# A change to a kernel

A Trainium2 kernel in raw Bass. Each change is traced through the code before it is run; then its result is given, and at the end why.

## The inputs

From the reference program:

~~~python
kernel_name = 'mk_hybrid_d2_jaxref_r8_256fc8'
~~~

The reference program's inputs, by name, type and shape:

~~~text
L0_attn_a_x: float32 [2, 1024, 128]
L0_attn_a_w_in: float32 [384, 128]
L0_attn_a_w_out: float32 [128, 128]
L0_attn_b_norm1_w: float32 [128]
L0_attn_b_norm2_w: float32 [128]
L0_attn_b_g_wq: float32 [128, 128]
L0_attn_b_g_kv_down: float32 [128, 32]
L0_attn_b_g_k_up: float32 [32, 32]
L0_attn_b_g_v_up: float32 [32, 32]
L0_attn_b_g_wo: float32 [128, 128]
L0_attn_b_l_wq: float32 [128, 128]
L0_attn_b_l_wk: float32 [128, 32]
L0_attn_b_l_wv: float32 [128, 32]
L0_attn_b_l_wo: float32 [128, 128]
L0_ffn_w_freq_real: float32 [128, 128]
L0_ffn_w_freq_imag: float32 [128, 128]
L0_ffn_bias: float32 [128]
L1_attn_a_W: float32 [128, 128]
L1_attn_a_b: float32 [128]
L1_attn_b_sf_w: float32 [128, 128]
L1_attn_b_sf_b: float32 [128]
L1_attn_b_mask: float32 [128, 128]
L1_attn_b_wq: float32 [128, 128]
L1_attn_b_bq: float32 [128]
L1_attn_b_wk: float32 [128, 128]
L1_attn_b_bk: float32 [128]
L1_attn_b_wv: float32 [128, 128]
L1_attn_b_bv: float32 [128]
L1_attn_b_wo: float32 [128, 128]
L1_attn_b_bo: float32 [128]
L1_attn_b_ff1_w: float32 [512, 128]
L1_attn_b_ff1_b: float32 [512]
L1_attn_b_ff2_w: float32 [128, 512]
L1_attn_b_ff2_b: float32 [128]
L1_attn_b_g1: float32 [128]
L1_attn_b_b1: float32 [128]
L1_attn_b_g2: float32 [128]
L1_attn_b_b2: float32 [128]
L1_attn_b_g3: float32 [128]
L1_attn_b_b3: float32 [128]
L1_ffn_input_ids: int32 [2, 64]
L1_ffn_gate_w: float32 [16, 128]
L1_ffn_gate_b: float32 [16]
L1_ffn_w13: float32 [16, 128, 128]
L1_ffn_w2: float32 [16, 128, 64]
L1_ffn_w13_s: float32 [128, 128]
L1_ffn_w2_s: float32 [128, 64]
~~~

## The kernel

This version passes the check below. Parts that the changes do not touch are left out, as marked.

~~~python
from contextlib import ExitStack
import numpy as np
import concourse.bass as bass
from concourse import mybir
F32 = mybir.dt.float32
BF16 = mybir.dt.bfloat16
BF16_NP = mybir.dt.np(BF16)
ALU = mybir.AluOpType
ACT = mybir.ActivationFunctionType
AX = mybir.AxisListType
B, S, E = 2, 1024, 128
T = B * S
CH = 512
NC = T // CH
# ... lines 15 to 18 left out
G = 4
# ... lines 20 to 24 left out
SL = S + PAD
# ... lines 26 to 36 left out
AW, AG, AL, AR = 0, 1, 2, 3
# ... lines 38 to 41 left out
RECIP_OF = {AW: R_AW, AG: R_AG, AL: R_AL, AR: R_AR}
WCOLS = [
    ("a_wq", 128), ("a_wk", 128), ("a_wv", 128), ("a_wo", 128),
    ("g_wq", 128), ("g_wqr", 128), ("g_wo", 128), ("g_kvd", 128), ("g_kup", 32), ("g_kupr", 32), ("g_vup", 32),
# ... lines 46 to 53 left out
CCOLS = [("dft_c", 128), ("dft_s", 128), ("dft_ns", 128), ("idft_c", 128), ("idft_ns", 128), ("ident", 128),
         ("center", 128), ("mean", 128), ("ones", 128), ("head_q", 128), ("head_k", 32), ("offdiag", 128),
# ... lines 56 to 64 left out
WAT, WN = columns(WCOLS)
CAT, CN = columns(CCOLS)
BAT, BN = columns(BCOLS)
VAT = {name: i for i, name in enumerate(VCOLS)}
def build(nc, xt, wp, vp, cp, bp, rope_q, rope_k, bias_q, bias_k, out):
    ctx = ExitStack()
    with ctx:
        def sb(name, shape, dt):
            return ctx.enter_context(nc.sbuf_tensor(name, shape, dt))
        def sem(name):
            return ctx.enter_context(nc.semaphore(name))
# ... lines 76 to 78 left out
        wsb = sb("wsb", [P, WN], F32)
        vsb = sb("vsb", [P, len(VCOLS)], F32)
        csb = sb("csb", [P, CN], F32)
# ... lines 82 to 87 left out
        nsq = sb("nsq", [P, NC, CH], F32)
# ... lines 89 to 94 left out
        stf = sb("stf", [P, B * G * (S + SL) // 2], F32)
        work = sb("work", [P, 16 * CH], F32)
        qst = stf[:, 0:B * G * S // 2].bitcast(BF16).rearrange("p (b g s) -> p b g s", b=B, g=G)
        kst = stf[:, B * G * S // 2:].bitcast(BF16).rearrange("p (b g s) -> p b g s", b=B, g=G)
        oev = aux[:, 0:4 * CH].rearrange("p (b s) -> p b s", b=B)
        vg = aux[:, 4 * CH:6 * CH].rearrange("p (b t g v) -> p b t g v", b=B, t=KT, g=G)
        prob = work[:].rearrange("p (s g w) -> p s g w", s=2, g=G)
        wbf = work[:, 0:12 * CH].bitcast(BF16).rearrange("p (t b i s) -> p t b i s", t=2, b=B, i=3)
        qf = work[:, 12 * CH:14 * CH].rearrange("p (m s) -> p m s", m=2)
        rem = work[:, 14 * CH:16 * CH].rearrange("p (m s) -> p m s", m=2)
        rope_t = aux[:].rearrange("p (m k s) -> p m k s", m=2, k=3)
        ot = nsq[:].rearrange("p c s -> p (c s)")
        dt_ = nrr[:].rearrange("p c s -> p (c s)")
        rcp = work[:, 0:12 * CH].rearrange("p (k c s) -> p k c s", k=3, c=NC)
        xtr = stf[:, 0:T]
        zr = stf[:, T:2 * T].rearrange("p (t d) -> p t d", t=B * KT)
        dacc = stf[:, 2 * T:3 * T]
        dloc = stf[:, 3 * T:4 * T]
        comb = stf[:, 0:T // 2].bitcast(BF16)
        moe = work[:, 0:12 * CH].rearrange("p (k m s) -> p k m s", k=6, m=2)
        rt = stf[:, T:T + 2048]
        cparts = stf[:, 2 * T:2 * T + 768].bitcast(BF16).rearrange("p (t i e) -> p t i e", i=3, e=32)
        shared = work[:, 12 * CH:14 * CH].rearrange("p (m s) -> p m s", m=2)
        ffh = work[:, 0:8 * CH].rearrange("p (m k s) -> p m k s", m=2, k=4)
        ps = ctx.enter_context(nc.psum_tensor("ps", [P, 8, CH], F32))
        def bank(i):
            return ps[:, i, :]
        def two(i):
            return ps[:, i:i + 2, :].rearrange("p a s -> p (a s)")
        def w_(name, rows=P):
            a, b = WAT[name]
            return wsb[0:rows, a:b]
        def c_(name, rows=P):
            a, b = CAT[name]
            return csb[0:rows, a:b]
        def b_(name):
            a, b = BAT[name]
            return bsb[:, a:b]
        def v_(name, rows=P):
            return vsb[0:rows, VAT[name]:VAT[name] + 1]
        def ch(t, c):
            return t[:, c * CH:(c + 1) * CH]
        scr_q = nc.dram_tensor("scr_q", (B, NG, 3, D, G * S), BF16, kind="Internal").ap()
        scr_k = nc.dram_tensor("scr_k", (B, NG, 3, D, G * SL), BF16, kind="Internal").ap()
# ... lines 139 to 144 stand in the diff
        s_set = sem("memory_set")
        s_zero = sem("stack_rows_zeroed")
        s_fa = sem("fourier_a")
        s_fb = sem("fourier_b")
        n_cen = sem("norm_centered")
        n_sq = sem("norm_squared")
        n_var = sem("norm_variance")
        n_ln = sem("norm_log")
        n_r = sem("norm_factor")
        n_half = sem("norm_scaled")
        n_z = sem("norm_done")
        s_lin = sem("layer_out")
        s_res = sem("residual_done")
        s_mid = sem("residual_mid")
        p_mm = sem("proj_in_psum")
        p_t = sem("rope_products")
        p_rot = sem("rope_sum")
        p_sq = sem("head_squares")
        p_var = sem("head_variance")
        p_ln = sem("head_log")
        p_r = sem("head_factor")
        p_f = sem("proj_float")
        p_fn = sem("proj_normed")
# ... lines 168 to 172 left out
        p_vf = sem("values_copied")
# ... lines 174 to 245 left out
                (h, z, "ln", "g3", "b3", (s_res, U_AR)),
                (x, z, "ln", None, None, (s_res, U_FF)),
            ][n]
        N_OF = {AW: 0, AG: 3, AL: 4, AR: 10}
        def wait_source(eng, n, c):
            s, k = nrm(n)[5]
            eng.wait_ge(s, 16 * NC if k is None else 4 * k + c + 1)
        def outputs(u, c):
            return 4 * (u - (u > U_LOC)) + c + 1
        def spread_bank(c, j):
            return 4 + (c + 1 + (c + j) % 2) % 4
        ROUTE_STEPS = 16
        def pieces(step, g):
            if step < 4:
                return [(step, P * step, P * step, CH), (step, CH, CH, S)]
            if step == 4:
                return [(5, 5 * P, 0, 3 * P), (7, 7 * P, 3 * P, 4 * P), (4, 4 * P, CH, S)]
            return [(6, 6 * P, 2 * P * g, 2 * P * g + 2 * P)]
        LAG = (1, 2, 2, 1)
        MAX_AFTER = (2, 2, 2, 2, 2, 2, 2, 2)
        STEPS = 6
        UNITS = 5 * G + 1
        @block.sync
# ... lines 269 to 280 stand in the diff
            def store_parts(a, b):
                for i in range(3):
                    for t in range(2):
                        rows = KVH * D if t and GQA[a] else P
                        dst = scr_q if t == 0 else (scr_kg if GQA[a] else scr_k)
                        done = 8 * a + 2 * (CB * b + CB - 1) + t + 1
                        sp.wait_ge([p_1, p_2, p_3][i], done)
                        if dst is scr_kg:
                            to = dst[b, :, i].rearrange("g d s -> d g s")[:, :, PAD:SL]
                        else:
                            to = dst[b, :, i].rearrange("g d (h s) -> g (d h) s", h=G)
                            if t:
                                to = to[:, :, PAD:SL]
                        sp.dma_start(to, wbf[0:rows, t, b, i]).then_inc(s_scr[b], 16)
                sp.wait_ge(s_scr[b], 16 * 6 * (a + 1))
            def load_q(a, g, b):
                q = A[a]
                parts = scr_q[b, bass.ds(g, 1)].rearrange("g i d s -> (g i) d s")
                for i in range(3):
                    sp.dma_start(qst[3 * D * i:3 * D * (i + 1), b].rearrange("p h s -> p (h s)"),
                                 parts[i:i + 1].broadcast_to([3, D, G * S])).then_inc(q["stack"][b], 16)
                if a == AW:
                    sp.dma_start(qst[ROWS:ROWS + XROWS, b], bias_q[:, bass.ds(G * g, G), :])\
                      .then_inc(q["stack"][b], 16)
            def load_k(a, g, b):
                q = A[a]
                nh = 1 if GQA[a] else G
                parts = (scr_kg if GQA[a] else scr_k)[b, bass.ds(g, 1)].rearrange("g j d s -> g (j d) s")
                sp.dma_start(kst[0:ROWS, b, 0:nh, :].rearrange("p h s -> p (h s)"),
                             parts.broadcast_to([3, 3 * D, nh * SL])).then_inc(q["stack"][b], 16)
                if a == AW:
                    sp.dma_start(kst[ROWS:ROWS + XROWS, b], bias_k[:, bass.ds(G * g, G), :])\
                      .then_inc(q["stack"][b], 16)
            def load_max(g, b):
                sp.wait_ge(w_n, 4 * (2 * g + b + 1))
                for i in range(3):
                    r = ROWS + XROWS - 3 + i
                    sp.dma_start(qst[r:r + 1, b].rearrange("p g s -> p (g s)"), mxp[:, b, i, :]).then_inc(w_l[b], 16)
            def store_out(a, g, b, last):
                q = A[a]
                sp.wait_ge(q["oev"][b], g + 2)
                if last:
                    for k, t in ((1, dt_), (0, ot)):
                        for g4 in range(G):
                            to = D * (G * g + g4)
                            sp.dma_start(t[to:to + D, b * S:(b + 1) * S],
                                         oev[32 * g4 + k * D:32 * g4 + (k + 1) * D, b, :])\
                              .then_inc((s_ol if k == 0 else s_dl)[b], 16)
                    return
                sp.dma_start(scr_o[bass.ds(g, 1), :, b * S:(b + 1) * S].rearrange("g p s -> (g p) s"),
                             oev[:, b, :]).then_inc(q["st"][b], 16)
            def attention(a):
                q = A[a]
# ... lines 334 to 340 stand in the diff
                    load_k(a, 0, b)
                if a == AW:
                    load_max(0, 0)
                def body(g, last):
                    for b in range(B):
                        if not last:
                            if a in (AW, AL):
                                sp.wait_ge(q["unit"][1], 8 * g + 4 * b + 4)
# ... lines 349 to 358 stand in the diff
                for b in range(B):
                    sp.wait_ge(q["st"][b], 16 * NG)
                    for k, t in ((1, dt_), (0, ot)):
                        src = scr_o[0:NG - 1].rearrange("g (q r) s -> (g q) r s", q=G)
                        sp.dma_start(t[0:G * D * (NG - 1), b * S:(b + 1) * S],
# ... lines 364 to 370 stand in the diff
                         zeros[:, 0:2 * PAD]).then_inc(s_pad, 16)
            sp.wait_ge(s_pad, 32)
            attention(AW)
            rope_load(0)
            attention(AG)
            sp.wait_ge(p_t, 8)
            rope_load(1)
            attention(AL)
            attention(AR)
            for c in range(NC):
                sp.wait_ge(s_res, 4 * U_M1 + c + 1)
                sp.dma_start(out[:, c * CH:(c + 1) * CH], ch(x, c)).then_inc(s_out, 16)
            sp.wait_ge(s_out, 16 * NC)
        @block.gpsimd
        def _(pool):
            def rest_of(a):
                def third(m):
                    k = 8 * a + m
                    c, t = m // 2, m % 2
                    r = KVH * D if t and GQA[a] else P
                    pool.wait_ge(p_2, k + 1)
                    part = wbf[0:r, t, c // CB, :, (c % CB) * CH:(c % CB + 1) * CH]
                    nc.gpsimd.tensor_tensor(part[:, 2], rem[0:r, t], part[:, 1], ALU.subtract).then_inc(p_3, 1)
# ... lines 394 to 400 left out
                            pool.wait_ge(p_r1, k - 1)
                        nc.gpsimd.tensor_tensor(qf[0:r, t], rope_t[0:r, t, 0], rope_t[0:r, t, 2], ALU.mult)\
                            .then_inc(p_fn, 1)
                    if m >= LAG[a]:
                        third(m - LAG[a])
            def group_values(a):
                q = A[a]
                pool.wait_ge(p_vf, 4 * (a + 1))
                pool.wait_ge(p_3, 8 * (a + 1))
                nvh, nh = (1, 1) if GQA[a] else (G, G)
                with pool.Fori(0, NG) as g:
                    for b in range(B):
                        pool.wait_ge(q["oev"][b], g + 1)
                        nc.gpsimd.tensor_copy(vg[:, b, :, 0:nh, :],
                                              vf[:, b * KT:(b + 1) * KT, bass.ds(nvh * g, nvh), :])\
                            .then_inc(q["vg"][b], 1)
            def reciprocal(i):
                for c in range(NC):
                    d = ch(dloc if i == R_LOC else dt_, c)
                    pool.wait_ge(d_0, 4 * i + c + 1)
                    nc.gpsimd.tensor_tensor(rcp[:, 1, c], d, rcp[:, 0, c], ALU.mult).then_inc(d_u, 1)
            def attention(a):
# ... lines 423 to 429 stand in the diff
            def moe_layer(i):
                pool.wait_ge(s_res, 4 * (U_LOC, U_AR)[i] + 4)
                nc.gpsimd.memset(cparts, 0.0).then_inc(m_z, 1)
                pool.wait_ge(m_z, 2 * i + 1)
                nc.gpsimd.memset(comb[96:P, :], 0.0).then_inc(m_z, 1)
                pool.wait_ge(m_z, 2 * i + 2)
                for c in range(NC + 1):
                    k = NC * i + c
                    if c < NC:
                        pool.wait_ge(e_a, k + 1)
                        if c >= 2:
                            pool.wait_ge(e_y, k - 1)
                            pool.wait_ge(e_x, k - 1)
                        nc.gpsimd.tensor_tensor(moe[0:INTER, 5, c % 2], moe[0:INTER, 3, c % 2],
                                                moe[0:INTER, 4, c % 2], ALU.mult).then_inc(e_m, 1)
                    if c:
                        pool.wait_ge(e_m, min(k + 1, NC * i + NC))
# ... lines 447 to 456 stand in the diff
                pool.wait_ge(l_e, v + 1)
                nc.gpsimd.tensor_tensor(blk, blk, c_("offdiag"), ALU.mult).then_inc(l_p, 1)
            reciprocal(R_LOC)
            moe_layer(0)
            attention(AR)
            moe_layer(1)
        @block.scalar
        def _(act):
            def norm(n):
                src, _, kind, _, _, _ = nrm(n)
                for c in range(NC):
                    i = 4 * n + c
                    if kind == "ln":
                        act.wait_ge(n_cen, i + 1 - 4 * (n > 3) - 4 * (n > 4))
                        nc.scalar.activation(nsq[:, c], bank(c), ACT.Square).then_inc(n_sq, 1)
                    else:
                        wait_source(act, n, c)
                        nc.scalar.activation(nsq[:, c], ch(src, c), ACT.Square).then_inc(n_sq, 1)
                e = eps[:, 0:1] if kind == "ln" else eps[:, 1:2]
                for c in range(NC):
                    i = 4 * n + c
                    act.wait_ge(n_var, i + 1)
                    nc.scalar.activation(nrr[:, c], bank(4 + c), ACT.Ln, bias=e).then_inc(n_ln, 1)
                    act.wait_ge(n_ln, i + 1)
                    nc.scalar.activation(nrr[:, c], nrr[:, c], ACT.Exp, scale=-0.5).then_inc(n_r, 1)
            def parts_of(a):
# ... lines 483 to 499 left out
                for m in range(2 * NC + LAG[a]):
# ... lines 501 to 514 left out
                    if m < 2 * NC:
                        act.wait_ge(p_var, kr + 1)
                        nc.scalar.activation(rt_[:, 2], ps[0:r, 2 * (m % 3), :], ACT.Ln, bias=eps[0:r, 1:2])\
# ... lines 518 to 525 left out
            def band_soft(a):
                q = A[a]
                w = W_A if a == AW else W_L
# ... lines 529 to 531 left out
                with act.Fori(0, NG) as g:
                    for b in range(B):
                        for st in range(2):
                            act.wait_ge(q["pv"][st], 2 * g + b + 1)
                            for g4 in range(G):
                                k = G * st + g4
                                act.wait_ge(q["unit"][k % 2], 8 * g + 4 * b + k // 2 + 1)
                                src = ps[:, 2 * (k % 2):2 * (k % 2) + 2, 0:2 * w]
# ... lines 540 to 560 left out
            def reciprocal(i):
                if i != R_LOC:
                    a = {r: a for a, r in RECIP_OF.items()}[i]
                    act.wait_ge(A[a]["pv"][1], (2 if a in (AW, AL) else 6) * NG + 1)
# ... lines 565 to 577 left out
            def moe_layer(i):
# ... lines 579 to 581 left out
                for c in range(NC + 1):
                    k = NC * i + c
                    if c < NC:
                        act.wait_ge(e_gu, k + 1)
                        if c >= 2:
                            act.wait_ge(e_m, k - 1)
                        nc.scalar.activation(moe[0:INTER, 3, c % 2], ps[0:INTER, c % 2, :], ACT.Silu)
                        nc.scalar.activation(moe[0:INTER, 4, c % 2], ps[0:INTER, 2 + c % 2, :], ACT.Copy)\
                            .then_inc(e_a, 1)
                    if c:
                        act.wait_ge(e_y, k)
                        if c > 2:
                            act.wait_ge(e_x, k - 2)
                        nc.scalar.activation(shared[:, (c - 1) % 2], bank(4 + c - 1), ACT.Copy).then_inc(e_o, 1)
                for c in range(NC):
                    act.wait_ge(m_t, NC * i + c + 1)
                    nc.scalar.activation(comb[0:96, c * CH:(c + 1) * CH], bank(4 + c)[0:96], ACT.Copy)\
                        .then_inc(m_cs, 1)
                for c in range(NC):
                    for j in range(NPAIR):
                        k = (i * NC + c) * NPAIR + j
                        act.wait_ge(m_gu, k + 1)
                        if k >= 2:
                            act.wait_ge(m_su, k - 1)
# ... lines 606 to 615 stand in the diff
            norm(2)
            norm(3)
            parts_of(AG)
            full_soft(AG)
            reciprocal(R_AG)
            norm(4)
            parts_of(AL)
            band_soft(AL)
            reciprocal(R_AL)
            norm(5)
            norm(6)
            for c in range(NC):
                act.wait_ge(l_xt, c + 1)
                nc.scalar.activation(ch(xtr, c), bank(c), ACT.Identity, bias=v_("loc_b")).then_inc(l_xc, 1)
            for v in range(B * KT):
                act.wait_ge(l_w, v + 1)
                nc.scalar.activation(work[:, (2 + v % 2) * S:(3 + v % 2) * S], work[:, (v % 2) * S:(v % 2 + 1) * S],
                                     ACT.Tanh).then_inc(l_th, 1)
                act.wait_ge(l_th, v + 1)
                if v >= 2:
                    act.wait_ge(l_pv, v - 1)
                    act.wait_ge(l_acc, v - 1)
                nc.scalar.activation(work[:, (4 + v % 2) * S:(5 + v % 2) * S],
                                     work[:, (2 + v % 2) * S:(3 + v % 2) * S], ACT.Exp).then_inc(l_e, 1)
            nc.scalar.preload_act_table_set(LOG_EXP)
            reciprocal(R_LOC)
            norm(7)
            moe_layer(0)
            nc.scalar.preload_act_table_set(LOG_EXP)
            norm(8)
            norm(9)
            norm(10)
            parts_of(AR)
            full_soft(AR)
            reciprocal(R_AR)
            norm(11)
            for c in range(NC):
                for j in range(FF // P):
                    k = 4 * c + j
                    act.wait_ge(f_h, k + 1)
                    if c >= 2:
                        act.wait_ge(s_lin, outputs(U_FF, c - 2))
                    nc.scalar.activation(ffh[:, c % 2, j], bank(j), ACT.Relu,
                                         bias=v_(f"ff1_b{j}")).then_inc(f_r, 1)
            norm(12)
# ... lines 661 to 667 stand in the diff
            nc.vector.memzero(ps[:, 6:8, :]).then_inc(s_set, 1)
            def norm(n):
                src, dst, kind, g, b, _ = nrm(n)
                for c in range(NC):
                    i = 4 * n + c
                    dve.wait_ge(n_r, i + 1)
                    if kind == "rms":
                        nc.vector.scalar_tensor_tensor(out=ch(dst, c), in0=ch(src, c), scalar=v_(g), in1=nrr[:, c],
                                                       op0=ALU.mult, op1=ALU.mult).then_inc(n_z, 1)
                    elif g is None:
                        nc.vector.tensor_tensor(ch(dst, c), bank(c), nrr[:, c], ALU.mult).then_inc(n_z, 1)
                    else:
                        nc.vector.scalar_tensor_tensor(out=ch(dst, c), in0=bank(c), scalar=v_(g), in1=nrr[:, c],
                                                       op0=ALU.mult, op1=ALU.mult).then_inc(n_half, 1)
                        dve.wait_ge(n_half, 4 * (n - 9) + c + 1)
                        nc.vector.tensor_scalar(ch(dst, c), ch(dst, c), v_(b), None, ALU.add).then_inc(n_z, 1)
            def residual(u, dst, c, bias=None, src=None):
                dve.wait_ge(s_lin, outputs(u, c))
                last = u in (U_AL, U_FF)
                if bias is None:
                    ins = nc.vector.tensor_tensor(ch(dst, c), bank(4 + c), ch(dst, c), ALU.add)
                else:
                    ins = nc.vector.scalar_tensor_tensor(out=ch(dst, c), in0=bank(4 + c), scalar=v_(bias),
                                                         in1=ch(dst, c), op0=ALU.add, op1=ALU.add)
                if not last:
# ... lines 693 to 697 left out
            def project(a):
                nvh = KVH if GQA[a] else H
                def rotary(m):
# ... lines 701 to 710 left out
                    nc.vector.tensor_tensor(rt_[:, 0], ps[0:r, 2 * (m % 3), :], tab[:, 0, cols], ALU.mult)
                    nc.vector.tensor_tensor(rt_[:, 1], ps[0:r, 2 * (m % 3) + 1, :], tab[:, 1, cols], ALU.mult)\
# ... lines 713 to 737 left out
                def copy_values(c):
# ... lines 739 to 748 left out
                    ins.then_inc(p_vf, 1)
# ... lines 750 to 756 left out
            def copy_out(a, g, b):
                q = A[a]
                dve.wait_ge(q["pv"][1], (2 * g + b + 2) if a in (AW, AL) else (6 * g + 3 * b + 4))
                dve.wait_ge(q["st"][b], 16 * g + 16)
                nc.vector.tensor_copy(oev[:, b, :], two(6)).then_inc(q["oev"][b], 1)
            def attention_loop(a):
# ... lines 763 to 765 left out
                if a == AW:
# ... lines 767 to 803 left out
                def body(g, last):
                    for b in range(B):
                        if a == AW and not (last and b == B - 1):
# ... lines 807 to 810 left out
                if a == AW:
# ... lines 812 to 835 left out
            def moe_layer(i):
# ... lines 837 to 884 left out
                after()
                done(nc.vector.tensor_tensor(rest, cw, cparts[:, :, 0, 0:NE], ALU.subtract))
                after()
                done(nc.vector.tensor_copy(cparts[:, :, 1, 0:NE], rest))
                after()
                done(nc.vector.tensor_tensor(cparts[:, :, 2, 0:NE], rest, cparts[:, :, 1, 0:NE], ALU.subtract))
                assert step[0] == k0 + ROUTE_STEPS
                for c in range(NC):
                    for j in range(NPAIR):
                        k = (i * NC + c) * NPAIR + j
                        dve.wait_ge(m_sg, k + 1)
                        if k >= 2:
                            if j != 1:
                                dve.wait_ge(m_y, ((k - 2) // NPAIR) * (NPAIR - 1) + (k - 2) % NPAIR + 1)
                            else:
                                dve.wait_ge(s_lin, outputs((U_M0, U_M1)[i], c - 1))
                        nc.vector.tensor_tensor(moe[:, 1, k % 2], bank(2 + k % 2), moe[:, 0, k % 2], ALU.mult)\
                            .then_inc(m_su, 1)
                        dve.wait_ge(m_su, k + 1)
                        nc.vector.tensor_tensor(moe[:, 2, k % 2], bank(spread_bank(c, j)), moe[:, 1, k % 2],
                                                ALU.mult).then_inc(m_h, 1)
                        if c and j == 1:
                            dve.wait_ge(e_x, NC * i + c)
# ... lines 908 to 925 stand in the diff
            for c in range(NC):
                residual(U_F0, x, c, "f_b")
            norm(2)
            norm(3)
            project(AG)
            attention_loop(AG)
            attention_end(AG, U_AG, h)
            norm(4)
            project(AL)
            attention_loop(AL)
            attention_end(AL, U_AL, h)
            norm(5)
            for c in range(NC):
                residual(U_F1, x, c, "f_b")
            norm(6)
            for c in range(NC):
                dve.wait_ge(l_tr, c + 1)
                nc.vector.tensor_copy(zr[:, 4 * c:4 * c + 4, :].rearrange("p t d -> p (t d)"), bank(4 + c))\
                    .then_inc(l_tc, 1)
            near = c_("near")
            for v in range(B * KT + 1):
                if v < B * KT:
# ... lines 948 to 951 left out
                    nc.vector.tensor_tensor(work[:, (v % 2) * S:(v % 2 + 1) * S], two(2 * (v % 2)),
                                            near[:, P * (KT - 1 - t):P * (KT - 1 - t) + S], ALU.mult)\
                        .then_inc(l_w, 1)
                if v:
# ... lines 956 to 958 left out
                    wt = work[:, (4 + u % 2) * S:(5 + u % 2) * S]
# ... lines 960 to 986 left out
            project(AR)
# ... lines 988 to 995 left out
        def _(pe):
            def mm(o, l, r, start=True, stop=True):
                return nc.tensor.matmul(o, l, r, start=start, stop=stop, skip_group_check=True)
            def norm(n):
                src, _, kind, _, _, _ = nrm(n)
                if kind == "ln":
                    for c in range(NC):
                        wait_source(pe, n, c)
                        mm(bank(c), c_("center"), ch(src, c)).then_inc(n_cen, 1)
                for c in range(NC):
                    pe.wait_ge(n_sq, 4 * n + c + 1)
                    mm(bank(4 + c), c_("mean"), nsq[:, c]).then_inc(n_var, 1)
            def project(a):
                n = N_OF[a]
                if a == AW:
                    wq, wk, wv = [(w_("a_wq"),)], [(w_("a_wk"),)], w_("a_wv")
                if a == AR:
                    wq, wk, wv = [(w_("r_wq"),)], [(w_("r_wk"),)], w_("r_wv")
                if a == AG:
                    wq, wk, wv = [(w_("g_wq"), w_("g_wqr"))], [(g_kv[:, 0:32], g_kv[:, 32:64])], g_kv[:, 64:96]
                if a == AL:
                    wq, wk, wv = [(w_("l_wq"), w_("l_wqr"))], [(w_("l_wk"), w_("l_wkr"))], w_("l_wv")
                r_v = KVH * D if GQA[a] else P
                def values_by_token(c):
                    if ROPE[a]:
                        if c < 2:
                            pe.wait_ge(n_z, 4 * n + 3 + c)
                        else:
                            pe.wait_ge(p_vf, 4 * a + c - 1)
                    else:
                        pe.wait_ge(p_f, (8 if a == AR else 0) + 2 * c + 1)
                    for tt in range(4):
                        ins = mm(bank(6 + c % 2 if ROPE[a] else c)[:, tt * r_v:(tt + 1) * r_v],
                                 z[:, (4 * c + tt) * P:(4 * c + tt + 1) * P], wv)
                    ins.then_inc(p_v, 1)
                for m in range(2 * NC + 1):
                    c, t = m // 2, m % 2
                    kr = 8 * a + m - 8
                    if m < 2 * NC:
                        if t == 0:
                            pe.wait_ge(n_z, 4 * n + c + 1)
                        ws = (wk if t else wq)[0]
                        if ROPE[a]:
                            r = KVH * D if t else P
                            if m >= 3:
                                pe.wait_ge(p_ln, kr - 2)
                            mm(ps[0:r, 2 * (m % 3), :], ws[0], ch(z, c))
                            mm(ps[0:r, 2 * (m % 3) + 1, :], ws[1], ch(z, c)).then_inc(p_mm, 1)
                        else:
                            mm(bank(c + 4 * t), ws[0], ch(z, c)).then_inc(p_mm, 1)
                    if m and t == 0:
                        values_by_token(c - 1)
                    if m and ROPE[a]:
                        u, tu = m - 1, (m - 1) % 2
                        r = KVH * D if tu else P
                        pe.wait_ge(p_sq, kr)
                        mm(ps[0:r, 2 * (u % 3), :], c_("head_k", r) if tu else c_("head_q"), rope_t[0:r, tu, 1])\
                            .then_inc(p_var, 1)
            def start_loop(a):
# ... lines 1055 to 1057 left out
                pe.wait_ge(p_vf, 4 * (a + 1))
                pe.wait_ge(p_2, 8 * (a + 1))
            def band_loop(a):
                q = A[a]
                w = W_A if a == AW else W_L
                mask = b_("band_a") if a == AW else b_("band_l")
                start_loop(a)
                def max_unit(g, b, k):
# ... lines 1066 to 1069 left out
                    mm(bank(4 + k % 2)[:, 0:2 * W_A], b_("ident"), b_("band_q"), True, False)
                    for j in range(2):
                        t = j0 + j
                        ins = mm(bank(4 + k % 2)[:, j * W_A:(j + 1) * W_A], qst[:, b, g4, t * P:(t + 1) * P],
                                 kst[:, b, g4, t * P:t * P + W_A], False, j == 1)
                    ins.then_inc(w_s[k % 2], 1)
                def transposed_maxima(g, b):
                    pe.wait_ge(w_m[0], 18 * g + 9 * b + 8 + 1)
                    pe.wait_ge(w_m[1], 16 * g + 8 * b + 8 + 1)
                    nc.tensor.transpose(bank(4)[0:G * KT, 0:P], mxq[:, b, :], c_("ident")).then_inc(w_t, 1)
                def score_unit(g, b, k):
# ... lines 1081 to 1083 left out
                    for half in range(2):
                        o = bank(2 * (k % 2) + half)
                        mm(o[:, 0:2 * w], b_("ident"), mask, True, False)
                        for j in range(2):
                            t = 4 * st + 2 * half + j
                            wt = min(w, S - t * P)
                            ins = mm(o[:, j * w:j * w + wt], kst[:, b, kg, PAD + t * P:PAD + (t + 1) * P],
                                     qst[:, b, g4, t * P:t * P + wt], False, j == 1)
                    ins.then_inc(q["unit"][k % 2], 1)
                def values(g, b, st):
# ... lines 1094 to 1099 left out
                    for j in range(4):
# ... lines 1101 to 1104 left out
                        for lo, hi in cuts:
                            for g4 in range(G):
                                kg = 0 if GQA[a] else g4
                                ins = mm(two(6)[32 * g4:32 * g4 + VW, lo:hi], vg[:, b, t, kg, :],
# ... lines 1109 to 1112 left out
                def body(g, last):
                    for b in range(B):
                        if a == AW:
# ... lines 1116 to 1119 left out
                        ahead = a == AW and not (last and b == B - 1)
# ... lines 1121 to 1130 left out
                if a == AW:
# ... lines 1132 to 1140 left out
            def full_loop(a):
                q = A[a]
                start_loop(a)
                def scores(g, b, st):
                    for g4 in range(G):
# ... lines 1146 to 1150 left out
                        for t, q0, lo, hi in reversed(pieces(st, g4)):
                            mm(o[:, lo:hi], kst[:, b, kg, PAD + t * P:PAD + (t + 1) * P],
                               qst[:, b, g4, q0:q0 + hi - lo], True, q0 != t * P)
                            if q0 == t * P:
                                ins = mm(o[:, lo:lo + P], b_("ident"), b_("causal"), False, True)
                        if st < 5 or g4 == G - 1:
                            ins.then_inc(q["unit"][k % 3], 1)
                def values(g, b, st):
# ... lines 1159 to 1164 left out
                    for n in range(len(pieces(st, 0))):
                        for g4 in range(G):
# ... lines 1167 to 1169 left out
                            ins = mm(two(6)[32 * g4:32 * g4 + VW, q0:q0 + hi - lo], vg[:, b, t, kg, :],
                                     pb[:, lo:hi], t == 0, t == KT - 1)
                    ins.then_inc(q["pv"][st % 2], 1)
                def body(g, last):
                    for b in range(B):
# ... lines 1175 to 1177 left out
                        for st in range(STEPS):
                            if st + 1 < STEPS:
                                scores(g, b, st + 1)
                            elif a == AG and not (last and b == B - 1):
# ... lines 1182 to 1194 left out
            def attention_end(a, u, wo):
                i = RECIP_OF[a]
                for c in range(NC):
                    pe.wait_ge(d_o, 4 * i + c + 1)
                    mm(bank(4 + c), w_(wo), ch(ot, c)).then_inc(s_lin, 1)
            def linear(u, n, lhs):
                for c in range(NC):
                    pe.wait_ge(n_z, 4 * n + c + 1)
                    mm(bank(4 + c), lhs, ch(z, c)).then_inc(s_lin, 1)
            def moe_layer(i, n):
                pe.wait_ge(n_z, 4 * n + NC)
                for t in range(T // P):
                    ins = mm(bank(7)[:, t * NE:(t + 1) * NE], z[:, t * P:(t + 1) * P], w_("gate_w"))
# ... lines 1208 to 1210 left out
                for c in range(NC + 1):
                    k = NC * i + c
                    if c < NC:
                        if c >= 2:
                            pe.wait_ge(e_a, k - 1)
                        mm(ps[0:INTER, c % 2, :], wg, ch(z, c))
                        mm(ps[0:INTER, 2 + c % 2, :], wu, ch(z, c)).then_inc(e_gu, 1)
                    if c:
# ... lines 1219 to 1221 left out
                        mm(bank(4 + c - 1), wd, moe[0:INTER, 5, (c - 1) % 2]).then_inc(e_y, 1)
                pe.wait_ge(e_a, NC * (i + 1))
                def gate_up(c, j):
# ... lines 1225 to 1227 left out
                    mm(bank(k % 2), w_("w_gate")[:, j * P:(j + 1) * P], ch(z, c))
                    mm(bank(2 + k % 2), w_("w_up")[:, j * P:(j + 1) * P], ch(z, c))
                def spread(c, j):
                    k = (i * NC + c) * NPAIR + j
                    if k - 1 > i * NC * NPAIR:
                        pe.wait_ge(m_h, k - 1)
                    mm(bank(spread_bank(c, j)), b_("spread")[:, j * P:(j + 1) * P], ch(comb, c)).then_inc(m_gu, 1)
                def down(c, j):
                    k = (i * NC + c) * NPAIR + j
                    pe.wait_ge(m_h, k + 1)
                    return mm(bank(4 + c), w_("w_down")[:, j * P:(j + 1) * P], moe[:, 2, k % 2], j == 0, j == NPAIR - 1)
                gate_up(0, 0)
                pe.wait_ge(m_d, ROUTE_STEPS * (i + 1))
                pe.wait_ge(e_o, NC * (i + 1))
                for c in range(NC):
                    for tt in range(4):
                        ins = mm(bank(4 + c)[0:96, tt * P:(tt + 1) * P],
                                 cparts[:, 4 * c + tt].rearrange("p i e -> p (i e)"), b_("ident"))
                    ins.then_inc(m_t, 1)
                pe.wait_ge(m_cs, NC * (i + 1))
                spread(0, 0)
                todo = [(c, j) for c in range(NC) for j in range(NPAIR)]
                for n_, (c, j) in enumerate(todo):
                    if n_ + 1 < len(todo):
# ... lines 1252 to 1272 stand in the diff
            linear(U_F0, 1, fm[:])
            norm(2)
            norm(3)
            project(AG)
            full_loop(AG)
            attention_end(AG, U_AG, "g_wo")
            norm(4)
            project(AL)
            band_loop(AL)
            attention_end(AL, U_AL, "l_wo")
            norm(5)
            linear(U_F1, 5, fm[:])
            norm(6)
            for c in range(NC):
                pe.wait_ge(n_z, 4 * 6 + c + 1)
                mm(bank(c), w_("loc_w"), ch(z, c)).then_inc(l_xt, 1)
                for tt in range(4):
                    t = 4 * c + tt
                    ins = nc.tensor.transpose(bank(4 + c)[:, tt * P:(tt + 1) * P], z[:, t * P:(t + 1) * P],
                                              c_("ident"))
                ins.then_inc(l_tr, 1)
            pe.wait_ge(l_xc, NC)
            pe.wait_ge(l_tc, NC)
            for v in range(B * KT + 1):
                if v < B * KT:
# ... lines 1298 to 1300 left out
                    for half in range(2):
                        ins = mm(bank(2 * (v % 2) + half), z[:, v * P:(v + 1) * P], ch(xtr, CB * b + half))
                    ins.then_inc(l_s, 1)
                if v:
# ... lines 1305 to 1307 left out
                    for half in range(2):
                        ins = mm(bank(4 + CB * b + half), zr[:, u, :],
                                 work[:, (4 + u % 2) * S + half * CH:(4 + u % 2) * S + (half + 1) * CH],
                                 u % KT == 0, u % KT == KT - 1)
                    ins.then_inc(l_pv, 1)
            for c in range(NC):
# ... lines 1314 to 1316 left out
                mm(bank(c), c_("ones"), ch(dacc, c)).then_inc(l_den, 1)
# ... lines 1318 to 1323 left out
            project(AR)
# ... lines 1325 to 1327 left out
            for c in range(NC):
                pe.wait_ge(n_z, 4 * 11 + c + 1)
                for j in range(FF // P):
# ... lines 1331 to 1334 left out
                    mm(bank(j), w_("ff1")[:, j * P:(j + 1) * P], ch(z, c)).then_inc(f_h, 1)
                for j in range(FF // P):
                    pe.wait_ge(f_r, 4 * c + j + 1)
                    ins = mm(bank(4 + c), w_("ff2")[:, j * P:(j + 1) * P], ffh[:, c % 2, j], j == 0, j == 3)
# ... lines 1339 to 1348 left out
def float_constants():
    c = np.zeros((P, CN), np.float32)
    def put(name, v):
        a, b = CAT[name]
# ... lines 1353 to 1358 left out
    put("idft_c", np.cos(ang) / P)
    put("idft_ns", -np.sin(ang) / P)
# ... lines 1361 to 1363 left out
    put("ones", np.ones((P, P)))
# ... lines 1365 to 1428 left out
def kernel(**inputs):
# ... lines 1430 to 1436 left out
    w = np.zeros((P, WN), np.float32)
    def put(name, a):
        lo, hi = WAT[name]
# ... lines 1440 to 1444 left out
    put("a_wo", v["L0_attn_a_w_out"].T)
    put("g_wq", v["L0_attn_b_g_wq"][:, pq])
# ... lines 1447 to 1475 left out
    lo, hi = WAT["w_down"]
# ... lines 1477 to 1501 left out
~~~

## The check

Each version is built for the chip and then run in the instruction-level simulator with its race detector on. The run must end, and the outputs must be finite and agree with the reference within bounds. A version can fail by a data race, a semaphore race, a deadlock, NaN or inf, wrong values, a read of memory that it has not written, or a refusal by the build. The simulator fills memory that was never written with NaN and refuses most reads of bytes that still belong to an earlier tile.

## Change 1, to the kernel above

~~~diff
--- before.py
+++ after.py
@@ -139,6 +139,8 @@
         scr_kg = nc.dram_tensor("scr_kg", (B, KVH, 3, D, SL), BF16, kind="Internal").ap()
         scr_o = nc.dram_tensor("scr_o", (NG, P, T), F32, kind="Internal").ap()
         s_x = sem("x_loaded")
+        s_nc = sem("norm_constants_loaded")
+        s_w0 = sem("first_weights_loaded")
         s_w = sem("weights_loaded")
         s_cst = sem("constants_loaded")
         s_rope = sem("rope_loaded")
@@ -269,12 +271,14 @@
         def _(sp):
             for c in range(NC):
                 sp.dma_start(ch(x, c), xt[:, c * CH:(c + 1) * CH]).then_inc(s_x, 16)
-            sp.dma_start(csb[:], cp).then_inc(s_cst, 16)
+            n_first = CAT["ones"][0]
+            w_first = WAT["a_wo"][0]
+            sp.dma_start(csb[:, 0:n_first], cp[:, 0:n_first]).then_inc(s_nc, 16)
+            sp.dma_start(wsb[:, 0:w_first], wp[:, 0:w_first]).then_inc(s_w0, 16)
             sp.dma_start(bsb[:], bp).then_inc(s_cst, 16)
             sp.dma_start(vsb[:], vp).then_inc(s_cst, 16)
-            half = WAT["g_wq"][0]
-            sp.dma_start(wsb[:, 0:half], wp[:, 0:half]).then_inc(s_w, 16)
-            sp.dma_start(wsb[:, half:WN], wp[:, half:WN]).then_inc(s_w, 16)
+            sp.dma_start(csb[:, n_first:CN], cp[:, n_first:CN]).then_inc(s_cst, 16)
+            sp.dma_start(wsb[:, w_first:WN], wp[:, w_first:WN]).then_inc(s_w, 16)
             def rope_load(i):
                 sp.dma_start(ropeq[:], rope_q[i].rearrange("k p s -> p k s")).then_inc(s_rope, 16)
                 sp.dma_start(ropek[:], rope_k[i].rearrange("k p s -> p k s")).then_inc(s_rope, 16)
@@ -334,7 +338,7 @@
                 for b in range(B):
                     sp.sem_inc(q["st"][b], 16)
                 if a != AW:
-                    sp.wait_ge(s_zero, a)
+                    sp.wait_ge(s_zero, a + 1)
                 for b in range(B):
                     store_parts(a, b)
                     load_q(a, 0, b)
@@ -349,10 +353,9 @@
                             else:
                                 sp.wait_ge(q["unit"][2], 14 * g + 7 * b + 7)
                             load_q(a, g + 1, b)
+                            load_k(a, g + 1, b)
                         if a == AW and not (last and b == B - 1):
                             load_max(g + (b + 1) // B, (b + 1) % B)
-                        if not last:
-                            load_k(a, g + 1, b)
                         store_out(a, g, b, last)
                 with sp.Fori(0, NG - 1) as g:
                     body(g, False)
@@ -364,7 +367,7 @@
                                      src[:, k * D:(k + 1) * D, b * S:(b + 1) * S])\
                           .then_inc((s_ol if k == 0 else s_dl)[b], 16)
                 body(NG - 1, True)
-            sp.wait_ge(s_set, 1)
+            sp.wait_ge(s_zero, 1)
             zeros = stf[0:B * NG * 3 * D // 2, 0:G * PAD].bitcast(BF16)
             sp.dma_start(scr_k.rearrange("b g i d (h s) -> (b g i d h) s", h=G)[:, 0:PAD], zeros).then_inc(s_pad, 16)
             sp.dma_start(scr_kg.rearrange("b g i d s -> (b g i d) s")[:, 0:PAD],
@@ -423,7 +426,7 @@
                 if a != AW:
                     pool.wait_ge(s_res, 4 * {AG: U_AW, AL: U_AG, AR: U_M0}[a] + 4)
                     nc.gpsimd.memset(stf[64:P, :], 0.0).then_inc(s_zero, 1)
-                    pool.wait_ge(s_zero, a)
+                    pool.wait_ge(s_zero, a + 1)
                 rest_of(a)
                 group_values(a)
                 reciprocal(RECIP_OF[a])
@@ -447,10 +450,12 @@
                         pool.wait_ge(e_o, k)
                         nc.gpsimd.tensor_tensor(ch(x, c - 1), ch(x, c - 1), shared[:, (c - 1) % 2], ALU.add)\
                             .then_inc(e_x, 1)
-            pool.wait_ge(s_cst, 48)
+            nc.gpsimd.memset(stf[:], 0.0).then_inc(s_zero, 1)
+            pool.wait_ge(s_zero, 1)
             attention(AW)
             attention(AG)
             attention(AL)
+            pool.wait_ge(s_cst, 48)
             for v in range(B * KT):
                 t = v % KT
                 blk = work[:, (4 + v % 2) * S + t * P:(4 + v % 2) * S + (t + 1) * P]
@@ -606,10 +611,10 @@
                         nc.scalar.activation(moe[:, 0, k % 2], bank(k % 2), ACT.Silu).then_inc(m_sg, 1)
             LOG_EXP = "natural_log_exp_and_others"
             nc.scalar.preload_act_table_set(LOG_EXP)
-            act.wait_ge(s_cst, 48)
-            act.wait_ge(s_set, 3)
+            act.wait_ge(s_set, 2)
             norm(0)
             parts_of(AW)
+            act.wait_ge(s_cst, 48)
             band_soft(AW)
             reciprocal(R_AW)
             norm(1)
@@ -661,7 +666,6 @@
             moe_layer(1)
         @block.vector
         def _(dve):
-            nc.vector.memzero(stf[:]).then_inc(s_set, 1)
             nc.vector.memset(eps[:, 0:1], 1e-5).then_inc(s_set, 1)
             nc.vector.memset(eps[:, 1:2], 1e-6).then_inc(s_set, 1)
             nc.vector.memset(vf[:, :, :, D:VW], 1.0).then_inc(s_set, 1)
@@ -908,18 +912,17 @@
                             residual(U_M0 if i == 0 else U_M1, x, c - 1)
                 dve.wait_ge(e_x, NC * i + NC)
                 residual(U_M0 if i == 0 else U_M1, x, NC - 1)
+            norm(0)
+            project(AW)
             for k in range(2):
                 dve.wait_ge(s_fa, k + 1)
-                nc.vector.tensor_copy(work[:, k * 128:(k + 1) * 128], ps[:, k, 0:128]).then_inc(s_fb, 1)
+                nc.vector.tensor_copy(nsq[:, k, 0:128], ps[:, k, 0:128]).then_inc(s_fb, 1)
             dve.wait_ge(s_fa, 3)
             nc.vector.tensor_copy(fm[:], ps[:, 2, 0:128]).then_inc(s_fb, 1)
             dve.wait_ge(s_fa, 4)
             nc.vector.tensor_copy(g_kv[:], ps[:, 3, 0:96]).then_inc(s_fb, 1)
-            dve.wait_ge(s_w, 32)
-            dve.wait_ge(s_cst, 48)
+            dve.wait_ge(s_w, 16)
             nc.vector.tensor_tensor(w_("sf_w"), w_("sf_w"), w_("sf_m"), ALU.mult).then_inc(s_fb, 1)
-            norm(0)
-            project(AW)
             attention_loop(AW)
             attention_end(AW, U_AW, x)
             norm(1)
@@ -1252,21 +1255,24 @@
                         gate_up(*todo[n_ + 1])
                         spread(*todo[n_ + 1])
                     down(c, j).then_inc(m_y if j < NPAIR - 1 else s_lin, 1)
+            pe.wait_ge(s_nc, 16)
+            norm(0)
+            pe.wait_ge(s_w0, 16)
+            project(AW)
+            pe.wait_ge(p_vf, NC)
             pe.wait_ge(s_cst, 48)
-            pe.wait_ge(s_w, 32)
+            pe.wait_ge(s_w, 16)
             mm(ps[:, 0, 0:128], w_("f_re"), c_("dft_c"), True, False)
             mm(ps[:, 0, 0:128], w_("f_im"), c_("dft_s"), False, True).then_inc(s_fa, 1)
             mm(ps[:, 1, 0:128], w_("f_im"), c_("dft_c"), True, False)
             mm(ps[:, 1, 0:128], w_("f_re"), c_("dft_ns"), False, True).then_inc(s_fa, 1)
             pe.wait_ge(s_fb, 2)
-            mm(ps[:, 2, 0:128], work[:, 0:128], c_("idft_c"), True, False)
-            mm(ps[:, 2, 0:128], work[:, 128:256], c_("idft_ns"), False, True).then_inc(s_fa, 1)
+            mm(ps[:, 2, 0:128], nsq[:, 0, 0:128], c_("idft_c"), True, False)
+            mm(ps[:, 2, 0:128], nsq[:, 1, 0:128], c_("idft_ns"), False, True).then_inc(s_fa, 1)
             a0 = WAT["g_kup"][0]
             mm(ps[:, 3, 0:96], w_("g_kvd", 32), wsb[0:32, a0:a0 + 96]).then_inc(s_fa, 1)
             pe.wait_ge(s_fb, 5)
-            pe.wait_ge(s_set, 5)
-            norm(0)
-            project(AW)
+            pe.wait_ge(s_set, 4)
             band_loop(AW)
             attention_end(AW, U_AW, "a_wo")
             norm(1)
~~~

### Trace

1. The hunks, in order.
 - Semaphores `s_nc` and `s_w0` are added.
 - SP loads: `csb` is split at column "ones" and `wsb` at "a_wo". `bsb`, `vsb` and the rest of `csb` count on `s_cst`; the rest of `wsb` counts on `s_w`.
 - SP attention: the `s_zero` wait moves from a to a + 1.
 - SP body: `load_k` moves ahead of `load_max`.
 - SP padding waits `s_zero` 1 instead of `s_set` 1.
 - Pool attention: `s_zero` becomes a + 1.
 - Pool start: it memsets `stf`, and its `s_cst` wait moves to before the "offdiag" loop.
 - ACT: `s_set` 3 becomes 2, and the `s_cst` wait moves after `parts_of(AW)`.
 - DVE: `memzero(stf)` goes.
 - DVE: `norm(0)` and `project(AW)` move ahead of the Fourier copies, which now use `nsq`; `s_w` 32 becomes 16, and the DVE `s_cst` wait goes.
 - PE: `norm(0)` and `project(AW)` move ahead of the Fourier matmuls, behind `s_nc` and `s_w0`. `s_set` 5 becomes 4 and now stands after them.

2. Load counts. `s_cst` gets 16 each from `bsb`, `vsb` and the tail of `csb`, making 48. `s_w` gets one DMA, 16. `s_nc` and `s_w0` get 16 each. All waits match full counts, which the Trainium skill (DMA) gives as the point where all data has landed. "center" and "mean" precede "ones" in `CCOLS`, so the `s_nc` part covers them. `a_wq`, `a_wk`, `a_wv` precede `a_wo`, so `s_w0` covers the non-rotary projection. Closed.

3. Does DVE `norm(0)` read `vsb` before it is loaded? Whether it does depends on the g of entry 0, whose list row is left out. The indices help: `act.wait_ge(n_cen, i + 1 - 4 * (n > 3) - 4 * (n > 4))` makes only 3 and 4 the non-"ln" norms in the low range, so n = 0 is "ln". `dve.wait_ge(n_half, 4 * (n - 9) + c + 1)` starts the gained norms at n = 9. Entry 0 therefore takes the `g is None` branch, `tensor_tensor(ch(dst, c), bank(c), nrr[:, c], ALU.mult)`, without `vsb`. Later DVE reads of `vsb` follow `s_fa`, which PE raises after `s_cst` 48. The inside of `parts_of(AW)` is partly left out; its printed lines name no `vsb` or `csb`.

4. `s_zero`. Pool raises it to 1 after `memset(stf[:])`, then to 2, 3, 4 for AG, AL, AR (a = 1, 2, 3). SP and Pool wait a + 1, the same numbers. SP waits 1 before using `zeros`, then `s_pad` 32 before loading `qst` and `kst`. PE reads the stacks only after SP's loads. The operand is SBUF, legal for Pool. Closed.

5. `load_k` earlier. For AW, g = 0, b = 0, SP has waited `unit[1]` >= 4, so the four odd units of (0, 0), k = 7 last, are done. PE matmuls complete in program order, so `kst[:, 0]` is free. At b = 1 the wait is 8. A middle trip, g = 1, b = 0, waits 12. The last trip has `last` true and does neither load. `load_max(g + 1, 0)` at b = 1 needs the maxima of (g + 1, 0), fed by the loads issued at b = 0. There is no cycle, and the moved DMA writes `kst` while `load_max` writes `qst`.

6. Fourier after the projection. PE waits `p_vf` >= 4 before writing banks 0 to 3. For AW values land in `bank(c)` after `p_f`, and `p_vf` = 4 says DVE copied them all. `nsq[:, 0:2, 0:128]` is written by DVE after `project(AW)`; PE's mean matmuls on `nsq` precede `n_var`, hence `n_r`, hence DVE's norm. The idft matmuls precede `s_fa` 3, which DVE waits for before `attention_loop(AW)`, so `ot` is reused later. `s_fb` receives 2 + 1 + 1 + 1 = 5, as PE waits. DVE runs `project(AW)` without needing Fourier, and PE's `p_vf` wait needs only that projection, so no deadlock shows in printed lines.

7. `s_set`. DVE now raises it for `eps[:, 0:1]`, `eps[:, 1:2]`, `vf` ones, and `memzero(ps[:, 6:8, :])`: 1, 2, 3, 4. ACT's wait for 2 covers both eps columns. PE's 4 covers the PSUM zero, but where does it stand? It stands after `norm(0)`, `project(AW)` and Fourier, directly before `band_loop(AW)`.

8. What writes banks 6 and 7 before that wait? PE `norm(0)` runs `mm(bank(4 + c), c_("mean"), nsq[:, c])`: c = 0, 1, 2, 3 give banks 4, 5, 6, 7. The c = 2 matmul waits `n_sq` >= 3. That comes from ACT `Square` of `bank(2)`, behind `n_cen` 3, which comes from PE behind `s_x` 64 and `s_nc` 16. ACT's only link to DVE is `s_set` >= 2, met after the second eps memset. The third and fourth DVE instructions are not covered.

9. Is there another path from `memzero` to that matmul? DVE's next semaphore increment after it is `n_z`, in `norm(0)`, which waits `n_r`, downstream of `n_var`. PE's `n_var` loop does not wait on `n_z`. The first PE wait behind DVE's program order is `n_z` in `project(AW)`, after the matmuls into banks 6 and 7. ACT's `Ln` read of `bank(6)` waits `n_var` 3 and is equally unordered with the memzero. The former PE wait of 5 before `norm(0)` covered this pair.

10. Does timing excuse it? PE first needs four x loads and the constants, so the memzero would usually finish earlier, but no semaphore says so. Were it late, it would zero the variances. The Trainium skill (PSUM) says a TensorE write and a VectorE write to one bank and quadrant at once raise a collision, and that guarding goes by bank. So the pair is a genuine unordered access, write against write, on all partitions of banks 6 and 7.

11. Weighing. Loads, `stf` zeroing, stack reuse and Fourier scratch close. The remaining fault is `memzero(ps[:, 6:8, :])` against `mm(bank(6), ...)` and `mm(bank(7), ...)` of `norm(0)`, met at the start of the kernel. Wrong values are only possible on an unlikely schedule, whereas the missing order exists on every schedule. The forecast is a reported data race in PSUM; the remaining doubt is a detector that goes by actual overlap in time.

Verdict before the run: it fails with a data race (chance of passing: 25 in 100).

### Result

The version failed with a data race.

~~~text
PsumBankConflict: PSUM bank conflict (core 0): PE WRITE(ps) and the earlier DVE WRITE(ps) both use PSUM bank 6, partitions 0-31, and nothing orders them: the earlier instruction is DVE instruction #4 and engine PE is only synchronized with DVE instructions through #2.
Prior Instruction I-2480 : DVE Memset out=[dt.uint32@ps_set+3072:[[4096, 128], [1, 1024]]] mode=Const constant=0  update:S[memory_set]++1
Current Instruction I-4136 :  PE Matmult wait:S[norm_squared]>=3 out=[dt.float32@ps_set+3072:[[4096, 128], [1, 512]]] in=[dt.float32@nsq_set+1024:[[2048, 128], [1, 512]], dt.float32@csb_set+896:[[3360, 128], [1, 128]]] start_tensor_calc=True stop_tensor_calc=True tile_size=(128, 128) tile_position=(0, 0)  update:S[norm_variance]++1
~~~

## Trying a fix

Steps 8 and 9 found this: DVE instruction #4 is the memzero of banks 6 and 7, and the PE Matmult waiting `norm_squared` >= 3 writes bank 6 knowing DVE only through #2. PE must wait `s_set` 4 before `norm(0)`, which covers bank 7 too.

~~~diff
--- before.py
+++ after.py
@@ -1257,4 +1257,5 @@
                     down(c, j).then_inc(m_y if j < NPAIR - 1 else s_lin, 1)
             pe.wait_ge(s_nc, 16)
+            pe.wait_ge(s_set, 4)
             norm(0)
             pe.wait_ge(s_w0, 16)
@@ -1273,5 +1274,4 @@
             mm(ps[:, 3, 0:96], w_("g_kvd", 32), wsb[0:32, a0:a0 + 96]).then_inc(s_fa, 1)
             pe.wait_ge(s_fb, 5)
-            pe.wait_ge(s_set, 4)
             band_loop(AW)
             attention_end(AW, U_AW, "a_wo")
~~~

PE now knows all four opening DVE writes before its first matmul. ACT reads banks 6 and 7 only after `n_var`, so it inherits that order. The four DVE instructions wait for nothing, so no cycle arises, and 4 is the full count. The remaining risk is a second fault hidden so far, in the left-out parts of the projection or in the moved Fourier work. The printed lines show none. Chance of passing: 85 in 100.

The patched version passed the check.

The run confirms that no further fault is reported once PE's count of 4 stands ahead of `norm(0)`; the patched version was not run on a chip. The patch cures the fault and keeps the rest of the change. Its wait also holds the centering matmuls, so they can no longer overlap DVE's opening writes. The wait did not have to stand there, as the try says it must: raising ACT's `act.wait_ge(s_set, 2)` to 4 would also order the memzero before the mean matmuls, since each of them waits for `n_sq`, which ACT raises after that wait. No run tested that version, and no run tested the two hunks apart.

## Why change 1 failed

The rule is the checker's and agrees with the Trainium skill (PSUM): accesses by two engines to one PSUM bank and quadrant need an order between them, and the guard goes by bank × quadrant. Before the change `pe.wait_ge(s_set, 5)`, ahead of `norm(0)`, covered all five DVE increments.

On a chip the skill page reports `PSUM_COLLISION` for a TensorE write with a VectorE write in one bank and quadrant at once. A late memset would also zero variances. Both depend on timing; not run.

The trace in hindsight. The forecast before the first run was right. Steps 8 and 9 decided it and hold.

Step 3 rested partly on left-out lines (the first entries of the `nrm` list, and `parts_of`); its inference from `n_cen` and `n_half` fits the printed code. Steps 5 and 6 lean on partly unprinted loops.

The result settles step 11's doubt: the checker reports the missing order. The pass of the patched version, which leaves the loads, `s_zero` counts, the earlier `load_k` and the `nsq` scratch as they were, agrees with steps 2 to 6 in the simulator.

To carry over. When a block of matmuls is moved ahead of a semaphore wait, list every PSUM bank and quadrant that the block writes. For each, check that some wait in front of the matmul, direct or through a third engine, covers every earlier read or write of it by another engine, counting increments up to that access.
